# A change to a kernel

A Trainium2 kernel in raw Bass. Each change is traced through the code before it is run; then its result is given, and at the end why.

## The inputs

From the reference program:

~~~python
kernel_name = 'mk_adj_preln_d2_adj_r2_f7a256'
~~~

The reference program's inputs, by name, type and shape:

~~~text
x: float32 [4096, 512]
adj: float32 [4096, 4096]
L0_gnn_key: float32 [4096, 512]
L0_gnn_value: float32 [4096, 512]
L0_gnn_Wq: float32 [512, 512]
L0_gnn_bq: float32 [512]
L0_gnn_Wk: float32 [512, 512]
L0_gnn_bk: float32 [512]
L0_gnn_Wv: float32 [512, 512]
L0_gnn_bv: float32 [512]
L0_gnn_Wm: float32 [512, 512]
L0_gnn_bm: float32 [512]
L1_gnn_weight: float32 [512, 512]
L1_gnn_bias: float32 [512]
~~~

## The kernel

This version passes the check below. Parts that the changes do not touch are left out, as marked.

~~~python
import concourse.bass as bass
from concourse import mybir
F32 = mybir.dt.float32
F16 = mybir.dt.float16
BF16 = mybir.dt.bfloat16
I32 = mybir.dt.int32
ALU = mybir.AluOpType
ACT = mybir.ActivationFunctionType
AX_X = mybir.AxisListType.X
AX_XY = mybir.AxisListType.XY
RMAX = bass.bass_isa.ReduceOp.max
RADD = bass.bass_isa.ReduceOp.add
P = 128
N = 4096
D = 512
DB = D // P
NT = N // P
GT = 4
NG = NT // GT
CH = N // D
HC = CH // 2
SC = N // HC
# ... lines 23 to 33 left out
def wait_from(eng, sem, count):
    if not isinstance(count, int) or count > 0:
# ... lines 36 to 46 left out
def program(nc, x, adj, key, value, wq, bq, wk, bk, wv, bv, wm, bm, w1, b1, out):
    from contextlib import ExitStack
    ctx = ExitStack()
    with ctx:
# ... lines 51 to 54 left out
        q_scr = nc.dram_tensor("q_scr", (NT, P, 2 * DB * P), F16, kind="Internal").ap()
# ... lines 56 to 61 left out
        R = sb("work_region", [P, 18 * KB], F32)
# ... lines 63 to 85 left out
        tt = [view(R, 16 * n, 16, F32) for n in range(2)]
        phl = view(R, 32, 16, F16).rearrange("p (h m) -> p h m", h=2)
        p32 = view(R, 48, 8, F32).rearrange("p (b m) -> p b m", b=2)
        pT = view(R, 56, 4, F16).rearrange("p (b t h n) -> p b t h n", b=2, t=4, h=2)
        qT = [view(R, 64 + 2 * n, 2, F16).rearrange("p (h a n) -> p h a n", h=2, a=DB) for n in range(2)]
# ... lines 91 to 129 left out
        rsum = sb("rsum", [P, HC], F32)
        rmax = sb("rmax", [P, HC], F32)
        nbias = sb("nbias", [P, 4], F32)
        linv = sb("linv", [P, 4], F32)
# ... lines 134 to 149 left out
        w2_stored, w1_stored = sem("w2_stored"), sem("w1_stored")
# ... lines 151 to 153 left out
        var_made, std_made, xn_made, h_hi, h_lo, r_made = [sem(n) for n in (
            "var_made", "std_made", "xn_made", "h_hi", "h_lo", "r_made")]
        hT_made, q_product, q32_made, q_hi, q_lo, q_stored = [sem(n) for n in (
            "hT_made", "q_product", "q32_made", "q_hi", "q_lo", "q_stored")]
# ... lines 158 to 160 left out
        adj_in = [sem(f"adj_in{b}") for b in range(2)]
        q_in = [sem(f"q_in{b}") for b in range(2)]
        scores_full, scores_scaled, hidden_found, scores_masked, max_chunk, shift_made = [sem(s) for s in (
            "scores_full", "scores_scaled", "hidden_found", "scores_masked", "max_chunk", "shift_made")]
        exp_made, p_hi, p_lo, pT_made, pT_evacuated = sem("exp_made"), sem("p_hi"), sem("p_lo"), sem("pT_made"), sem("pT_evacuated")
        context_full, context_made, context_stored, dve_att = sem("context_full"), sem("context_made"), sem("context_stored"), sem("dve_att")
        sum_made, inverse_made, abs_made = sem("sum_made"), sem("inverse_made"), sem("abs_made")
# ... lines 168 to 184 left out
        def rows(t, n=1):
            return bass.ds(t * P, n * P)
        def group_rows(t, g):
            return t[bass.ds(g * (GT * P), GT * P), :].rearrange("(s p) d -> p s d", p=P)
        def idx(tile):
            return 2 * tile[0] + tile[1]
# ... lines 191 to 194 left out
        VALUES_AFTER = {(0, n): n for n in range(1, NG - 1)}
        VALUES_AFTER[1, 0] = NG - 1
# ... lines 197 to 219 left out
        def projection_steps(eng, step):
            def group(k):
                return (k // 2, k % 2) if 0 <= k < NG else None
            def plain(k):
                step(group(k + 1), group(k), group(k - 1), group(k - 2))
            for k in range(-1, 3):
                plain(k)
            with eng.Fori(1, NG // 2 - 1) as j:
                step((j + 1, 0), (j, 1), (j, 0), (j - 1, 1))
                step((j + 1, 1), (j + 1, 0), (j, 1), (j, 0))
            for k in range(NG - 1, NG + 1):
                plain(k)
        @block.sync
        def _(sp):
            sp.dma_start(wq_s, wq.rearrange("(a p) d -> p a d", p=P)).then_inc(wqk_in, 16)
            sp.dma_start(wk_s, wk.rearrange("(a p) d -> p a d", p=P)).then_inc(wqk_in, 16)
            with nc.allow_non_contiguous_dma(reason="three vectors of 512, once"):
                for n, v in enumerate((bq, bk, bv)):
                    sp.dma_start(bcol[:, n, :], v.rearrange("(a p) -> p a", p=P)).then_inc(bias_in, 16)
            sp.dma_start(xg[0], group_rows(x, 0)).then_inc(x_loaded[0], 16)
            sp.dma_start(wm_s, wm.rearrange("(a p) d -> p a d", p=P)).then_inc(wvm_in, 16)
            sp.dma_start(wv_s, wv.rearrange("(a p) d -> p a d", p=P)).then_inc(wvm_in, 16)
            sp.dma_start(bm_b, bm.rearrange("(a d) -> a d", a=1).to_broadcast([P, D])).then_inc(wvm_in, 16)
            def group_loads(k, b):
                if not isinstance(k, int) or k >= 2:
                    sp.wait_ge(hT_made, GT * (k - 1))
                    sp.wait_ge(r_made, k - 1)
                if not isinstance(k, int) or k:
                    sp.dma_start(xg[b], group_rows(x, k)).then_inc(x_loaded[b], 16)
                if not isinstance(k, int) or k >= 2:
                    sp.wait_ge(key_scanned, k - 1)
                sp.dma_start(key32[:, bass.ds(k * GT, GT), :], group_rows(key, k)).then_inc(key_loaded[b], 16)
                wait_from(sp, value_scanned, k)
                sp.dma_start(value_scan, group_rows(value, k)).then_inc(vscan_in, 16)
            def store_queries(k):
                sp.wait_ge(q_hi, DB * (k + 1))
                sp.wait_ge(q_lo, DB * (k + 1))
                sp.dma_start(q_scr[bass.ds(k * GT, GT)].rearrange("s p m -> p s m"),
                             qst.rearrange("p s h a n -> p s (h a n)")).then_inc(q_stored, 16)
            group_loads(0, 0)
            group_loads(1, 1)
            sp.wait_ge(weight_product, 2 * DB + 2)
            sp.dma_start(w1_s, w1.rearrange("(a p) d -> p a d", p=P)).then_inc(w1_in, 16)
            group_loads(2, 0)
            with sp.Fori(1, NG // 2 - 1) as j:
                group_loads(2 * j + 1, 1)
                store_queries(2 * j - 2)
                group_loads(2 * j + 2, 0)
                store_queries(2 * j - 1)
            group_loads(NG - 1, 1)
            store_queries(NG - 4)
            store_queries(NG - 3)
            def load_values(g):
# ... lines 273 to 292 stand in the diff
                    sp.wait_ge(value_lo, g - 2)
                load_values(g)
                if g == 3:
                    sp.wait_ge(q_product, NG * DB)
                    sp.dma_start(tt[1], adj[rows(1), :]).then_inc(adj_in[1], 16)
                    sp.dma_start(qT[1], q_scr[1].rearrange("p (h a n) -> p h a n", h=2, a=DB)).then_inc(q_in[1], 16)
            def store_context(t):
                sp.wait_ge(context_made, t + 1)
                sp.dma_start(o_scr[rows(t), :], o32).then_inc(context_stored, 16)
            def attention_loads(j, b):
                t = 2 * j + b
                sp.wait_ge(exp_made, HC * (t - 1))
                sp.dma_start(tt[b], adj[rows(t), :]).then_inc(adj_in[b], 16)
                sp.wait_ge(scores_full, CH * (t - 1))
                sp.dma_start(qT[b], q_scr[bass.ds(t, 1)].rearrange("o p (h a n) -> p (o h) a n", h=2, a=DB)).then_inc(q_in[b], 16)
            attention_loads(1, 0)
            with sp.Fori(1, NT // 2 - 1) as j:
                attention_loads(j, 1)
                store_context(2 * j - 2)
                attention_loads(j + 1, 0)
                store_context(2 * j - 1)
            attention_loads(NT // 2 - 1, 1)
            store_context(NT - 4)
            store_context(NT - 3)
            def load_context(g):
                wait_from(sp, o_hi, g)
                wait_from(sp, o_lo, g)
                sp.dma_start(o_in, group_rows(o_scr, g)).then_inc(o_loaded, 16)
            sp.wait_ge(exp_made, HC * (NT - 1))
            sp.wait_ge(context_stored, 16 * (NT - 2))
            load_context(0)
            sp.dma_start(xs[0], group_rows(x, 0)).then_inc(x4_loaded[0], 16)
            sp.wait_ge(exp_made, HC * NT)
            sp.wait_ge(w2_stored, 16)
            sp.wait_ge(w1_stored, 16)
            sp.dma_start(w2p.rearrange("p a h d -> p (a h d)"), w2_scr).then_inc(proj_w_in, 16)
            sp.dma_start(w1p.rearrange("p a h d -> p (a h d)"), w1_scr).then_inc(proj_w_in, 16)
            sp.dma_start(b1_b, b1.rearrange("(a d) -> a d", a=1).to_broadcast([P, D])).then_inc(proj_w_in, 16)
            store_context(NT - 2)
            load_context(1)
            sp.wait_ge(context_full, NT)
            sp.dma_start(xs[1], group_rows(x, 1)).then_inc(x4_loaded[1], 16)
            store_context(NT - 1)
            sp.wait_ge(context_stored, 16 * NT)
            load_context(2)
            def load_x(g, b):
                sp.wait_ge(h2_hi, g - 1)
                sp.wait_ge(h2_lo, g - 1)
                sp.dma_start(xs[b], group_rows(x, g)).then_inc(x4_loaded[b], 16)
            def store_x1(g):
                sp.wait_ge(x1b_made, GT * g + GT)
                sp.dma_start(group_rows(x1_scr, g), x1b).then_inc(x1b_stored, 16)
            store_x1(0)
# ... lines 346 to 359 left out
            sp.dma_start(tt[0], adj[rows(0), :]).then_inc(adj5_in[0], 16)
            store_x1(NG - 1)
            sp.wait_ge(support_full, NT)
            sp.dma_start(tt[1], adj[rows(1), :]).then_inc(adj5_in[1], 16)
            sp.wait_ge(x1b_stored, 16 * NG)
            for b in range(2):
                sp.dma_start(x1_in[b], x1_scr[rows(b), :]).then_inc(x1_loaded[b], 16)
            def store_out(t, b):
                sp.wait_ge(out_made, t + 1)
                sp.dma_start(out[rows(t), :], o_out[b]).then_inc(out_stored[b], 16)
            with sp.Fori(1, NT // 2) as j:
                for b in range(2):
# ... lines 372 to 374 left out
                    sp.dma_start(tt[b], adj[rows(t), :]).then_inc(adj5_in[b], 16)
                    store_out(t - 2, b)
                    sp.dma_start(x1_in[b], x1_scr[rows(t), :]).then_inc(x1_loaded[b], 16)
# ... lines 378 to 382 left out
            with sp.If(sp.value_load(flag[0:1, 0:1], min_val=0, max_val=1) > 0):
                def rest_traffic(t):
                    wait_from(sp, fix_stored, 16 * t)
                    sp.dma_start(tt[0], adj[rows(t), :]).then_inc(adj6_in, 16)
                    sp.dma_start(fix_in, out[rows(t), :]).then_inc(fix_loaded, 16)
                    sp.wait_ge(fix_made, t + 1)
                    sp.dma_start(out[rows(t), :], fix_out).then_inc(fix_stored, 16)
# ... lines 390 to 394 left out
        def _(pool):
# ... lines 396 to 404 left out
            def query_step(a, g, d):
# ... lines 406 to 408 left out
                if d:
                    for o in range(DB):
                        pool.wait_ge(q_hi, DB * idx(d) + o + 1)
                        pool.tensor_tensor(qst[:, :, 1, o, :], q32[:, o % 2, :].rearrange("p (s n) -> p s n", s=GT),
                                           qst[:, :, 0, o, :], ALU.subtract).then_inc(q_lo, 1)
# ... lines 414 to 418 left out
            def projection_step(a, g, d, e):
                if g:
                    k = idx(g)
                    if isinstance(k, int) and k == 0:
                        pool.wait_ge(context_full, NT)
                    wait_from(pool, x1b_stored, 16 * k)
                    for s in range(GT):
                        pool.wait_ge(x1_made, GT * k + s + 1)
                        pool.tensor_tensor(x1b[:, s, :], xs[g[1]][:, s, :], b1_b, ALU.add).then_inc(x1b_made, 1)
                if a:
                    pool.wait_ge(x4_loaded[a[1]], 16 * a[0] + 16)
                    for s in range(GT):
                        pool.tensor_tensor(xs[a[1]][:, s, :], xs[a[1]][:, s, :], b2_b[:], ALU.add).then_inc(xb_made, 1)
# ... lines 432 to 435 left out
        def _(pe):
# ... lines 437 to 461 left out
                    last = pe.matmul(to[:, DB:DB + 1], bkb[:, a, :], bcol[:, 0, a:a + 1],
                                     start=(a == 0), stop=(a == DB - 1))
                return last
            weight_item(columns)
            pe.wait_ge(wvm_in, 48)
            pe.wait_ge(ident_made, 3)
            for a in range(DB):
                def turned(to, a=a):
                    for e in range(DB):
                        last = pe.transpose(to[:, e * P:(e + 1) * P], wm_s[:, e, a * P:(a + 1) * P], ident32[:])
                    return last
                weight_item(turned)
            pe.wait_ge(weight_evacuated, item[0])
            for d in range(DB):
                weight_item(product(lambda a: wv_s[:, a, d * P:(d + 1) * P], lambda a: wmT[:, a, :]))
            weight_item(product(lambda a: bvb[:, a, :], lambda a: wmT[:, a, :]))
            pe.wait_ge(weight_evacuated, item[0])
            def query_products(d):
                k = idx(d)
                pe.wait_ge(h_hi, GT * (k + 1))
                pe.wait_ge(h_lo, GT * (k + 1))
                if isinstance(k, int) and k == 0:
                    pe.wait_ge(weight_hi, 1)
                    pe.wait_ge(weight_lo, 1)
                for o in range(DB):
                    if not isinstance(k, int) or k:
                        pe.wait_ge(q32_made, DB * k + o - 3)
                    n = 0
                    for lh, rh in ((0, 0), (0, 1), (1, 0)):
                        for a in range(DB):
                            last = pe.matmul(bank(4 + o), mhl[:, a, lh, o * P:(o + 1) * P], hT[d[1]][:, rh, a, :],
                                             start=(n == 0), stop=(n == 3 * DB - 1))
                            n += 1
                    last.then_inc(q_product, 1)
            def turn_x(g):
                k = idx(g)
                if not isinstance(k, int) or k:
                    pe.wait_ge(h_hi, GT * k)
                    pe.wait_ge(h_lo, GT * k)
                for s in range(GT):
                    pe.wait_ge(xn_made, GT * k + s + 1)
                    for a in range(DB):
                        last = pe.transpose(bank(s)[:, a * P:(a + 1) * P], xg[g[1]][:, s, a * P:(a + 1) * P], ident32[:])
                    last.then_inc(hT_made, 1)
            def query_step(a, g, d):
                if g:
                    turn_x(g)
                if d:
                    query_products(d)
            pair = group_steps(query_step)
            with pe.Fori(1, NG // 2 - 1) as j:
                pair(j)
            last_pair = NG // 2 - 1
            query_step((last_pair, 1), (last_pair, 0), (last_pair - 1, 1))
# ... lines 516 to 521 stand in the diff
                    for a in range(DB):
                        last = pe.transpose(key_bank(t)[:, a * P:(a + 1) * P], key32[:, t, a * P:(a + 1) * P], ident32[:])
                    last.then_inc(keyT_made, 1)
            pe.wait_ge(key_scanned, NG)
            pe.wait_ge(h_hi, NG * GT)
# ... lines 527 to 533 stand in the diff
                pe.wait_ge(p_lo, HC * t + g // 2 + 1)
                if g >= 2 or not isinstance(t, int) or t:
                    pe.wait_ge(pT_evacuated, TG * t + g)
                to = bank16(4 + g % 2)
                for m in range(4):
                    for h in range(2):
                        last = pe.transpose(to[:, 2 * m + h, :], phl[:, h, (4 * g + m) * P:(4 * g + m + 1) * P], ident16[:])
                last.then_inc(pT_made, 1)
            def context_products(t, g):
                pe.wait_ge(pT_evacuated, TG * t + g + 1)
                for m in range(4):
                    for i, (lh, rh) in enumerate(((0, 0), (0, 1), (1, 0))):
                        last = pe.matmul(bank(6), pT[:, g % 2, m, lh, :], VV[:, 4 * g + m, rh, :],
                                         start=(g == 0 and m == 0 and i == 0), stop=(g == TG - 1 and m == 3 and i == 2))
                return last
            def attention_step(s, c):
                if s:
                    t = idx(s)
                    pe.wait_ge(q_in[s[1]], 16 * s[0] + 16)
                    for n in range(CH):
                        if not c:
                            if n + 2 < NG:
                                turn_keys(n + 2)
                            pe.wait_ge(key_hi, GT * (n + 1))
                            pe.wait_ge(key_lo, GT * (n + 1))
                        if c and n == CH - 1:
                            p_transposes(idx(c), 0)
                        if n >= 4 or c:
                            pe.wait_ge(scores_scaled, CH * t + n - 3)
                        i = 0
                        for lh, rh in ((0, 0), (0, 1), (1, 0)):
                            for a in range(DB):
                                last = pe.matmul(bank(n % 4), qT[s[1]][:, lh, a, :], KT[:, rh, a, n * D:(n + 1) * D],
                                                 start=(i == 0), stop=(i == 3 * DB - 1))
                                i += 1
                        last.then_inc(scores_full, 1)
                elif c:
                    p_transposes(idx(c), 0)
                if c:
                    t = idx(c)
                    wait_from(pe, context_made, t)
                    if isinstance(t, int) and t == 0:
                        pe.wait_ge(value_hi, NG)
                        pe.wait_ge(value_lo, NG)
                    for g in range(TG):
                        if g + 1 < TG:
                            p_transposes(t, g + 1)
                        last = context_products(t, g)
                    last.then_inc(context_full, 1)
            attention_steps(pe, attention_step)
            pe.wait_ge(proj_w_in, 48)
            def turn(first, src, g, s, evacuated, made):
                if s >= 2 or not isinstance(g, int) or g:
# ... lines 587 to 592 left out
            def group_product(first, left, w, g, s, taken, full):
                if s >= 2 or not isinstance(g, int) or g:
# ... lines 595 to 646 left out
            def adj_transposes(t, b, g):
                if g == 0:
                    pe.wait_ge(adj_rounded, t + 1)
                if g >= 2 or not isinstance(t, int) or t:
# ... lines 651 to 662 left out
            def conv_tile(t, b):
                if not isinstance(t, int) or t > 1:
# ... lines 665 to 682 left out
            with pe.If(pe.value_load(flag[0:1, 0:1], min_val=0, max_val=1) > 0):
                pe.wait_ge(sup32_made, 1)
                pe.wait_ge(out_made, NT)
                def rest_tile(t):
                    pe.wait_ge(rest_made, t + 1)
                    wait_from(pe, fix_made, t)
                    for q in range(8):
                        wait_from(pe, restT_evacuated, 8 * t + q)
                        for m in range(4):
                            last = pe.transpose(bank(4)[:, m * P:(m + 1) * P], tt[1][:, (4 * q + m) * P:(4 * q + m + 1) * P], ident32[:])
# ... lines 693 to 702 left out
        def _(act):
# ... lines 704 to 718 left out
                act.wait_ge(weight_product, n + 1)
                act.copy(home, bank(n % 8)[:, 0:home.shape[1]]).then_inc(weight_evacuated, 1)
                if n == 2 * DB + 1:
                    act.wait_ge(scales_made, 1)
                    act.wait_ge(weight_evacuated, n + 1)
                    act.activation(mhl[:, :, 0, :], m32, ACT.Copy, scale=col(G_M)).then_inc(weight_hi, 1)
            def upper_h(g):
                for s in range(GT):
                    act.wait_ge(hT_made, GT * idx(g) + s + 1)
                    act.activation(hT[g[1]][:, 0, :, s * P:(s + 1) * P], bank(s).rearrange("p (a n) -> p a n", a=DB),
                                   ACT.Relu).then_inc(h_hi, 1)
            def query(d, o):
                k = idx(d)
                act.wait_ge(q_product, DB * k + o + 1)
                if o >= 2 or not isinstance(k, int) or k:
                    act.wait_ge(q_hi, DB * k + o - 1)
                    act.wait_ge(q_lo, DB * k + o - 1)
                act.activation(q32[:, o % 2, :], bank(4 + o), ACT.Identity, bias=cq[:, o:o + 1],
                               scale=col(S_Q)).then_inc(q32_made, 1)
                act.wait_ge(q32_made, DB * k + o + 1)
                if o == 0:
                    wait_from(act, q_stored, 16 * k)
                act.copy(qst[:, :, 0, o, :], q32[:, o % 2, :].rearrange("p (s n) -> p s n", s=GT)).then_inc(q_hi, 1)
            def ahead_in_loop(a):
                return not isinstance(a[0], int) or a[0] > 0
            def query_step(a, g, d):
                if g:
                    upper_h(g)
                if d:
                    query(d, 0)
                if a and ahead_in_loop(a):
                    root(a)
                if d:
                    query(d, 1)
                if a and ahead_in_loop(a):
                    normalise(a)
                if d:
                    query(d, 2)
                    query(d, 3)
            pair = group_steps(query_step)
            with act.Fori(1, NG // 2 - 1) as j:
                pair(j)
            last_pair = NG // 2 - 1
            query_step((last_pair, 1), (last_pair, 0), (last_pair - 1, 1))
            query_step(None, (last_pair, 1), (last_pair, 0))
            act.wait_ge(scales_made, 2)
            for w, g, staged in ((w232, G_W2, w2hl), (w1_s, G_W1, w1hl)):
                act.activation(staged[:, :, 0, :], w, ACT.Copy, scale=col(g)).then_inc(weight_hi, 1)
            def upper_keys(g):
                for t in range(GT * g, GT * g + GT):
                    act.wait_ge(keyT_made, t + 1)
                    act.activation(KT[:, 0, :, t * P:(t + 1) * P], key_bank(t).rearrange("p (a n) -> p a n", a=DB),
                                   ACT.Copy, scale=col(G_K)).then_inc(key_hi, 1)
            def upper_values(g):
# ... lines 773 to 785 stand in the diff
                act.copy(pT[:, g % 2], bank16(4 + g % 2).rearrange("p (t h) n -> p t h n", h=2)).then_inc(pT_evacuated, 1)
            def attention_step(s, c):
                def magnitudes(n):
                    t = idx(s)
                    act.wait_ge(scores_scaled, CH * t + 2 * n + 2)
                    if n >= 2:
                        act.wait_ge(scores_masked, HC * t + n - 1)
                    elif c:
                        act.wait_ge(p_lo, HC * t)
                    else:
                        act.wait_ge(value_lo, 1)
                    act.activation(p32[:, n % 2, :], tt[s[1]][:, n * SC:(n + 1) * SC], ACT.Abs).then_inc(abs_made, 1)
                def exponentials(n):
                    t = idx(s)
                    if n == 0:
                        act.wait_ge(shift_made, t + 1)
                    if n >= 2:
                        act.wait_ge(p_lo, HC * t + n - 1)
                    act.activation(p32[:, n % 2, :], tt[s[1]][:, n * SC:(n + 1) * SC], ACT.Exp,
                                   bias=nbias[:, 2:3], scale=col(I_G), accum_out=rsum[:, n:n + 1]).then_inc(exp_made, 1)
                def upper_parts(n):
                    t = idx(s)
                    act.wait_ge(exp_made, HC * t + n + 1)
                    if not c:
                        act.wait_ge(value_lo, NG - 1)
                    if c:
                        act.wait_ge(pT_made, TG * idx(c) + 2 * n + 2)
                    act.copy(phl[:, 0, n * SC:(n + 1) * SC], p32[:, n % 2, :]).then_inc(p_hi, 1)
                if s and not c:
                    for n in range(CH):
                        if n + 2 < NG:
                            upper_keys(n + 2)
                        if (0, n) in VALUES_AFTER:
                            upper_values(VALUES_AFTER[0, n])
                        if n % 2 and n < CH - 1:
                            magnitudes(n // 2)
                elif s:
                    if isinstance(s[0], int) and idx(s) == 1:
                        upper_values(VALUES_AFTER[1, 0])
                    for n in range(HC - 1):
                        magnitudes(n)
                if c:
                    if isinstance(c[0], int) and idx(c) == 0:
                        act.wait_ge(value_lo, NG)
                    take_pT(idx(c), 0)
                if s:
                    magnitudes(HC - 1)
                if c:
                    take_pT(idx(c), 1)
                for g in range(2, TG):
                    if c:
                        take_pT(idx(c), g)
                    if s and g % 2 == 0:
                        exponentials(g // 2 - 1)
                    if s and g % 2:
                        upper_parts(g // 2 - 1)
                if s:
                    exponentials(HC - 1)
                    upper_parts(HC - 1)
            attention_steps(act, attention_step)
            def take_turned(to, g, s, bank0, made, evacuated):
                act.wait_ge(made, GT * g + s + 1)
                act.copy(to[:, s], bank16(bank0 + s % 2).rearrange("p (h a) n -> p h a n", h=2)).then_inc(evacuated, 1)
            def support_upper(e, s):
                t = GT * idx(e) + s
                act.wait_ge(support_full, t + 1)
                act.activation(SUP[:, bass.ds(t, 1), 0, :].rearrange("p t d -> p (t d)"), bank(6 + s % 2), ACT.Copy,
                               scale=SUPPORT_SCALE).then_inc(support_hi, 1)
            def projection_step(a, g, d, e):
                def take_o(s):
                    if a:
                        take_turned(oT, idx(a), s, 0, oT_made, oT_evacuated)
                def take_h2(s):
                    if d:
                        take_turned(h2T, idx(d), s, 2, h2T_made, h2T_evacuated)
                if a:
                    act.wait_ge(o_loaded, 16 * idx(a) + 16)
                    wait_from(act, oT_made, GT * idx(a))
                    act.copy(ohl[:, 0], o_in).then_inc(o_hi, 1)
                if d:
                    act.wait_ge(xn4_made, GT * idx(d) + GT)
                    wait_from(act, h2T_made, GT * idx(d))
                    act.activation(h2hl[:, 0], xs[d[1]], ACT.Relu).then_inc(h2_hi, 1)
                for s in range(3):
                    take_o(s)
                if g:
                    act.wait_ge(var4_made, idx(g) + 1)
                    act.activation(rs[:], mv[:, :, 1], ACT.Sqrt).then_inc(std4_made, 1)
                if e:
                    support_upper(e, 0)
                take_o(3)
                for s in range(3):
                    if e:
                        support_upper(e, s + 1)
                    take_h2(s)
                take_h2(3)
            act.wait_ge(p_lo, HC * NT)
            projection_steps(act, projection_step)
            projection_step(None, None, None, (NG // 2 - 1, 1))
            def take_aT(t):
                for g in range(4):
                    act.wait_ge(aT_made, 4 * t + g + 1)
                    act.copy(aT[:, g % 2], bank16(4 + g % 2, BF16)).then_inc(aT_evacuated, 1)
# ... lines 889 to 897 left out
        def _(dve):
# ... lines 899 to 906 left out
            def powers_below(first, last, scales):
# ... lines 908 to 912 left out
                own.mark(dve.reciprocal(gmx[:, first:last], fl[:, first:last]))
# ... lines 914 to 917 left out
            def layernorm(a, base):
                X = xg[a[1]]
# ... lines 920 to 930 left out
                dve.tensor_scalar(mv[:, :, 1], mv[:, :, 1], EPS, None, ALU.add).then_inc(var_made, 1)
            def norm_scales(a):
                dve.wait_ge(std_made, idx(a) + 1)
                own.mark(dve.reciprocal(rs[:], rs[:]))
# ... lines 935 to 946 left out
            def row_terms(g):
# ... lines 948 to 952 left out
                last.then_inc(r_made, 1)
            def lower_h(g):
                for s in range(GT):
                    dve.wait_ge(h_hi, GT * idx(g) + s + 1)
                    dve.scalar_tensor_tensor(hT[g[1]][:, 1, :, s * P:(s + 1) * P], bank(s).rearrange("p (a n) -> p a n", a=DB), 0.0,
                                             hT[g[1]][:, 0, :, s * P:(s + 1) * P], ALU.max, ALU.subtract).then_inc(h_lo, 1)
# ... lines 959 to 963 left out
            dve.tensor_reduce(mx[:, 1:2], cs[:, 0:DB], AX_X, ALU.max, apply_absolute_value=True).then_inc(maxima_made, 1)
            dve.wait_ge(maxima_shared, 1)
            own.mark(dve.tensor_scalar(sc[:, R0:R0 + 1], gmx[:, 0:1], float(D), gmx[:, 1:2], ALU.mult, ALU.add))
# ... lines 967 to 975 left out
            for a in range(DB):
                last = dve.scalar_tensor_tensor(mhl[:, a, 1, :], m32[:, a, :], col(G_M), mhl[:, a, 0, :], ALU.mult, ALU.subtract)
# ... lines 978 to 1000 left out
            last_pair = NG // 2 - 1
            query_step((last_pair, 1), (last_pair, 0), (last_pair - 1, 1))
            own.rebase(BASE2 + PER2 * NG)
            row_terms((last_pair, 1))
            dve.wait_ge(key_scanned, NG)
            dve.wait_ge(value_scanned, NG)
            dve.wait_ge(weight_evacuated, 15)
            dve.wait_ge(w1_in, 16)
            dve.wait_ge(wvm_in, 48)
            own.mark(dve.tensor_tensor(b2_b[:], b2_b[:], bm_b, ALU.add))
            for n, w in ((4, w232), (5, w1_s)):
                own.mark(dve.tensor_reduce(mx[:, n:n + 1], w, AX_XY, ALU.max, apply_absolute_value=True))
            dve.tensor_reduce(mx[:, 2:4], kmx[:], AX_X, ALU.max).then_inc(maxima_made, 1)
            lower_h((last_pair, 1))
            dve.wait_ge(maxima_shared, 2)
            powers_below(2, 6, G_K)
            own.mark(dve.tensor_scalar(col(G_QK), col(G_Q), col(G_K), None, ALU.mult))
            own.settle()
            own.mark(dve.tensor_scalar(col(S_R), col(G_QK), 1.0 / H_SCALE, None, ALU.mult))
            own.mark(dve.tensor_scalar(col(R0), cs[:, DB:DB + 1], col(G_QK), None, ALU.mult))
            own.mark(dve.tensor_scalar(col(G_ALL), col(G_QK), SCORE_DIV, None, ALU.mult))
            own.settle()
            own.mark(dve.reciprocal(col(I_G), col(G_ALL)))
            own.mark(dve.tensor_scalar(col(THR), col(G_ALL), NEAR_ZERO, None, ALU.mult))
            own.mark(dve.tensor_scalar(col(BIG), col(G_ALL), MASKED, None, ALU.mult))
            own.mark(dve.tensor_scalar(col(I_O), fl[:, 3:4], TOP ** -2, fl[:, 4:5], ALU.mult, ALU.mult))
            own.mark(dve.tensor_scalar(col(I_S), fl[:, 5:6], D / TOP, None, ALU.mult))
            own.settle()
            dve.wait_ge(r_made, NG)
            dve.tensor_scalar(r_s[:], r_s[:], col(S_R), col(R0), ALU.mult, ALU.add).then_inc(scales_made, 1)
            dve.wait_ge(scales_made, 2)
            for n, (w, g, staged) in enumerate(((w232, G_W2, w2hl), (w1_s, G_W1, w1hl))):
                dve.wait_ge(weight_hi, n + 2)
                dve.scalar_tensor_tensor(staged[:, :, 1, :], w, col(g), staged[:, :, 0, :], ALU.mult, ALU.subtract).then_inc(weight_lo, 1)
            def lower_keys(g):
                for t in range(GT * g, GT * g + GT):
                    dve.wait_ge(key_hi, t + 1)
                    dve.scalar_tensor_tensor(KT[:, 1, :, t * P:(t + 1) * P], key_bank(t).rearrange("p (a n) -> p a n", a=DB),
                                             col(G_K), KT[:, 0, :, t * P:(t + 1) * P], ALU.mult, ALU.subtract).then_inc(key_lo, 1)
            def lower_values(g):
                dve.wait_ge(value_hi, g + 1)
                dve.scalar_tensor_tensor(VV[:, g * GT:(g + 1) * GT, 1, :], value_homes[value_home(g)], col(G_V),
                                         VV[:, g * GT:(g + 1) * GT, 0, :], ALU.mult, ALU.subtract).then_inc(value_lo, 1)
            lower_keys(0)
            lower_values(0)
            lower_keys(1)
            att = Chain(dve, dve_att)
            def mask_chunk(t, T, m):
                wide = T[:, m * SC:(m + 1) * SC]
                dve.wait_ge(abs_made, HC * t + m + 1)
                dve.tensor_scalar(p32[:, m % 2, :], p32[:, m % 2, :], col(THR), col(BIG),
                                  ALU.is_lt, ALU.mult).then_inc(hidden_found, 1)
                dve.wait_ge(hidden_found, HC * t + m + 1)
# ... lines 1054 to 1063 stand in the diff
                            lower_keys(n + 2)
                        dve.wait_ge(scores_full, CH * t + n + 1)
                        chunk = T[:, n * D:(n + 1) * D]
                        dve.scalar_tensor_tensor(chunk, bank(n % 4), r_s[:, bass.ds(t, 1)], chunk,
# ... lines 1068 to 1076 stand in the diff
                    att.settle()
# ... lines 1078 to 1098 stand in the diff
            PER4 = 5
            def support_lower(e, s):
                t = GT * idx(e) + s
                dve.wait_ge(support_hi, t + 1)
                home = SUP[:, bass.ds(t, 1)]
                dve.scalar_tensor_tensor(home[:, :, 1, :].rearrange("p t d -> p (t d)"), bank(6 + s % 2), SUPPORT_SCALE,
                                         home[:, :, 0, :].rearrange("p t d -> p (t d)"), ALU.mult, ALU.subtract).then_inc(support_lo, 1)
            def projection_step(a, g, d, e):
                def first_x1(s):
                    k, X = idx(g), xs[g[1]]
                    if s == 0:
                        dve.wait_ge(xb_made, GT * k + GT)
                    dve.wait_ge(proj_full, GT * k + s + 1)
                    dve.scalar_tensor_tensor(X[:, s, :], bank(4 + s % 2), col(I_O), X[:, s, :],
                                             ALU.mult, ALU.add).then_inc(x1_made, 1)
                def statistics(s):
                    dve.wait_ge(x1_made, GT * idx(g) + s + 1)
                    return dve.bn_stats(stats[:, s, :], xs[g[1]][:, s, :])
                if a:
                    dve.wait_ge(o_hi, idx(a) + 1)
                    dve.tensor_tensor(ohl[:, 1], o_in, ohl[:, 0], ALU.subtract).then_inc(o_lo, 1)
                if g:
                    first_x1(0)
                    first_x1(1)
                    statistics(0)
                if d:
                    dve.wait_ge(h2_hi, idx(d) + 1)
                    dve.scalar_tensor_tensor(h2hl[:, 1].rearrange("p s d -> p (s d)"), xs[d[1]].rearrange("p s d -> p (s d)"), 0.0,
                                             h2hl[:, 0].rearrange("p s d -> p (s d)"), ALU.max, ALU.subtract).then_inc(h2_lo, 1)
                if g:
                    k, X = idx(g), xs[g[1]]
                    proj.rebase(PER4 * k)
                    first_x1(2)
                    statistics(1)
                    statistics(2)
                    first_x1(3)
                    proj.mark(statistics(3))
                    proj.settle()
                    proj.mark(dve.memset(rs[:], 0.0))
                    for s in range(GT):
                        last = dve.bn_aggr(mv[:, s, :], stats[:, s, :])
                    proj.mark(last)
                    proj.settle()
                    dve.tensor_scalar(mv[:, :, 1], mv[:, :, 1], EPS, None, ALU.add).then_inc(var4_made, 1)
                    dve.wait_ge(std4_made, k + 1)
                    proj.mark(dve.reciprocal(rs[:], rs[:]))
                    proj.settle()
                    proj.mark(dve.tensor_scalar(rs[:], rs[:], H_SCALE, None, ALU.mult))
                    proj.settle()
                    dve.wait_ge(x1b_made, GT * k + GT)
                    for s in range(GT):
                        dve.tensor_scalar(X[:, s, :], X[:, s, :], mv[:, s, 0:1], rs[:, s:s + 1],
                                          ALU.subtract, ALU.mult).then_inc(xn4_made, 1)
# ... lines 1152 to 1156 left out
            def conv_round(j, b):
                t = 2 * j + b
                dve.wait_ge(adj5_in[b], 16 * j + 16)
                if not isinstance(j, int) or t:
                    dve.wait_ge(aT_made, 4 * t - 4)
                wait_from(dve, adj_compared, t)
                dve.tensor_copy(a_bf[:, b, :], tt[b]).then_inc(adj_rounded, 1)
            def conv_compare(j, b):
                t = 2 * j + b
                dve.wait_ge(adj_rounded, t + 1)
                dve.scalar_tensor_tensor(unequal, tt[b], 0.0, a_bf[:, b, :], ALU.add, ALU.not_equal,
# ... lines 1168 to 1171 left out
            def conv_out(j, b):
# ... lines 1173 to 1176 left out
                dve.scalar_tensor_tensor(o_out[b], bank(6 + b), col(I_S), x1_in[b], ALU.mult, ALU.add).then_inc(out_made, 1)
# ... lines 1178 to 1194 left out
            dve.tensor_reduce(miss2[:, 0:1], miss[:], AX_X, ALU.add).then_inc(misses_summed, 1)
# ... lines 1196 to 1198 left out
            with dve.If(dve.value_load(flag[0:1, 0:1], min_val=0, max_val=1) > 0):
                dve.tensor_tensor(sup32, SUP[:, :, 0, :], SUP[:, :, 1, :], ALU.add).then_inc(sup32_made, 1)
                def rest_step(t):
                    dve.wait_ge(adj6_in, 16 * t + 16)
                    dve.tensor_copy(a_bf[:, 0, :], tt[0]).then_inc(rounded6, 1)
                    dve.wait_ge(rounded6, t + 1)
                    dve.tensor_tensor(tt[1], tt[0], a_bf[:, 0, :], ALU.subtract).then_inc(rest_made, 1)
# ... lines 1206 to 1208 left out
                    dve.scalar_tensor_tensor(fix_out, bank(6), col(I_S), fix_in, ALU.mult, ALU.add).then_inc(fix_made, 1)
# ... lines 1210 to 1212 left out
_INS = ["x", "adj", "L0_gnn_key", "L0_gnn_value", "L0_gnn_Wq", "L0_gnn_bq", "L0_gnn_Wk", "L0_gnn_bk",
# ... lines 1214 to 1229 left out
~~~

## The check

Each version is built for the chip and then run in the instruction-level simulator with its race detector on. The run must end, and the outputs must be finite and agree with the reference within bounds. A version can fail by a data race, a semaphore race, a deadlock, NaN or inf, wrong values, a read of memory that it has not written, or a refusal by the build. The simulator fills memory that was never written with NaN and refuses most reads of bytes that still belong to an earlier tile.

## Change 1, to the kernel above

~~~diff
--- before.py
+++ after.py
@@ -273,20 +273,21 @@
                 sp.dma_start(value_homes[value_home(g)], group_rows(value, g)).then_inc(value_loaded[value_home(g)], 16)
             sp.wait_ge(value_scanned, NG)
             load_values(0)
+            sp.wait_ge(hT_made, NG * GT)
+            sp.wait_ge(r_made, NG)
+            sp.dma_start(tt[0], adj[rows(0), :]).then_inc(adj_in[0], 16)
             store_queries(NG - 2)
             for n, (home, staged, stored) in enumerate(((w2_scr, w2hl, w2_stored), (w1_scr, w1hl, w1_stored))):
                 sp.wait_ge(weight_hi, n + 2)
                 sp.wait_ge(weight_lo, n + 2)
                 sp.dma_start(home, staged.rearrange("p a h d -> p (a h d)")).then_inc(stored, 16)
+            sp.wait_ge(w1_stored, 16)
+            sp.wait_ge(q_stored, 16 * (NG - 1))
+            sp.dma_start(qT[0], q_scr[0].rearrange("p (h a n) -> p h a n", h=2, a=DB)).then_inc(q_in[0], 16)
             sp.wait_ge(w2_stored, 16)
             load_values(1)
-            sp.wait_ge(hT_made, NG * GT)
-            sp.wait_ge(r_made, NG)
-            sp.dma_start(tt[0], adj[rows(0), :]).then_inc(adj_in[0], 16)
             store_queries(NG - 1)
             sp.wait_ge(q_stored, 16 * NG)
-            sp.wait_ge(w1_stored, 16)
-            sp.dma_start(qT[0], q_scr[0].rearrange("p (h a n) -> p h a n", h=2, a=DB)).then_inc(q_in[0], 16)
             for g in range(2, NG):
                 if g >= 4:
                     sp.wait_ge(value_hi, g - 2)
@@ -516,6 +517,8 @@
             query_step(None, (last_pair, 1), (last_pair, 0))
             def turn_keys(g):
                 for t in range(GT * g, GT * g + GT):
+                    if g == 1:
+                        pe.wait_ge(q32_made, (NG - 1) * DB + t - GT + 1)
                     if g >= 2:
                         pe.wait_ge(key_hi, t - 3)
                         pe.wait_ge(key_lo, t - 3)
@@ -527,7 +530,6 @@
             pe.wait_ge(h_lo, NG * GT)
             turn_keys(0)
             query_products((last_pair, 1))
-            pe.wait_ge(q32_made, NG * DB)
             turn_keys(1)
             def p_transposes(t, g):
                 pe.wait_ge(p_hi, HC * t + g // 2 + 1)
@@ -773,13 +775,15 @@
                 home = value_home(g)
                 act.wait_ge(value_loaded[home], 16 * ((g - 1) // 3 if g else 0) + 16)
                 act.activation(VV[:, g * GT:(g + 1) * GT, 0, :], value_homes[home], ACT.Copy, scale=col(G_V)).then_inc(value_hi, 1)
+            query((last_pair, 1), 0)
+            query((last_pair, 1), 1)
             act.wait_ge(weight_hi, 3)
             act.wait_ge(weight_lo, 3)
             act.wait_ge(q_product, DB * (NG - 1))
             upper_keys(0)
+            query((last_pair, 1), 2)
+            query((last_pair, 1), 3)
             upper_values(0)
-            for o in range(DB):
-                query((last_pair, 1), o)
             upper_keys(1)
             def take_pT(t, g):
                 act.wait_ge(pT_made, TG * t + g + 1)
@@ -1054,10 +1058,22 @@
                 dve.tensor_tensor(wide, wide, p32[:, m % 2, :], ALU.add).then_inc(scores_masked, 1)
                 dve.wait_ge(scores_masked, HC * t + m + 1)
                 dve.tensor_reduce(rmax[:, m:m + 1], wide, AX_X, ALU.max).then_inc(max_chunk, 1)
+            def lower_probs(t, m):
+                dve.wait_ge(p_hi, HC * t + m + 1)
+                dve.tensor_tensor(phl[:, 1, m * SC:(m + 1) * SC], p32[:, m % 2, :],
+                                  phl[:, 0, m * SC:(m + 1) * SC], ALU.subtract).then_inc(p_lo, 1)
+            FIRST_SPLIT_AFTER = {2: 0, 3: 1, 5: 2, 6: 3}
+            def inverse_of_sum(t):
+                dve.wait_ge(exp_made, HC * t + HC)
+                dve.tensor_reduce(linv[:, 0:1], rsum[:], AX_X, ALU.add).then_inc(sum_made, 1)
+                dve.wait_ge(sum_made, t + 1)
+                dve.reciprocal(linv[:, 1:2], linv[:, 0:1]).then_inc(inverse_made, 1)
+                dve.wait_ge(inverse_made, t + 1)
             def attention_step(s, c):
                 if s:
                     t = idx(s)
                     T = tt[s[1]]
+                    second = isinstance(t, int) and t == 1
                     dve.wait_ge(adj_in[s[1]], 16 * s[0] + 16)
                     for n in range(CH):
                         if not c and n + 2 < NG:
@@ -1068,9 +1084,14 @@
                                                  ALU.add, ALU.mult).then_inc(scores_scaled, 1)
                         if isinstance(t, int) and (t, n) in VALUES_AFTER:
                             lower_values(VALUES_AFTER[t, n])
-                        if n % 2 == 0 and n:
+                        if second and n in FIRST_SPLIT_AFTER:
+                            lower_probs(0, FIRST_SPLIT_AFTER[n])
+                        if n % 2 == 0 and n and not second:
                             mask_chunk(t, T, n // 2 - 1)
-                    mask_chunk(t, T, HC - 1)
+                    if second:
+                        inverse_of_sum(0)
+                    for m in range(0 if second else HC - 1, HC):
+                        mask_chunk(t, T, m)
                     dve.wait_ge(max_chunk, HC * t + HC)
                     att.rebase(2 * t)
                     att.mark(dve.tensor_reduce(nbias[:, 0:1], rmax[:], AX_X, ALU.max))
@@ -1078,21 +1099,15 @@
                     att.mark(dve.tensor_scalar(nbias[:, 1:2], nbias[:, 0:1], col(I_G), -1.0, ALU.mult, ALU.mult))
                     att.settle()
                     dve.tensor_scalar(nbias[:, 2:3], nbias[:, 1:2], P_SHIFT, None, ALU.add).then_inc(shift_made, 1)
-                if s:
+                if s and c:
                     for m in range(HC):
-                        dve.wait_ge(p_hi, HC * t + m + 1)
-                        dve.tensor_tensor(phl[:, 1, m * SC:(m + 1) * SC], p32[:, m % 2, :],
-                                          phl[:, 0, m * SC:(m + 1) * SC], ALU.subtract).then_inc(p_lo, 1)
+                        lower_probs(idx(s), m)
                 if c:
                     dve.wait_ge(context_full, idx(c) + 1)
                     wait_from(dve, context_stored, 16 * idx(c))
                     dve.tensor_scalar(o32, bank(6), linv[:, 1:2], None, ALU.mult).then_inc(context_made, 1)
-                if s:
-                    dve.wait_ge(exp_made, HC * t + HC)
-                    dve.tensor_reduce(linv[:, 0:1], rsum[:], AX_X, ALU.add).then_inc(sum_made, 1)
-                    dve.wait_ge(sum_made, t + 1)
-                    dve.reciprocal(linv[:, 1:2], linv[:, 0:1]).then_inc(inverse_made, 1)
-                    dve.wait_ge(inverse_made, t + 1)
+                if s and c:
+                    inverse_of_sum(idx(s))
             attention_steps(dve, attention_step)
             dve.wait_ge(proj_w_in, 48)
             proj = Chain(dve, dve_proj)
~~~

### Trace

1. The diff, hunk by hunk.
- SP: the `tt[0]` load moves before `store_queries(NG - 2)`. The `qT[0]` load moves before `load_values(1)`, with the `q_stored` wait at 16*(NG-1).
- PE: the single `q32_made` wait of NG*DB becomes one wait per tile in `turn_keys(1)` (PSUM banks).
- ACT: the four queries of group 7 move around `upper_keys(0)` and `upper_values(0)`.
- DVE, first: `lower_probs`, `FIRST_SPLIT_AFTER`, `inverse_of_sum` and `second` are defined (`phl`, `p32`, `rsum`, `linv`, `p_lo`).
- DVE, second: at t = 1 the splits of tile 0 go between score chunks, and the masks are delayed.
- DVE, third: splits and inverse at the end of a step now need `s and c`.

Constants: DB=4, NT=32, GT=4, NG=8, CH=8, HC=4, SC=1024.

2. SP, `tt[0]`. `sp.wait_ge(hT_made, NG * GT)` (32) and `sp.wait_ge(r_made, NG)` (8) travel with the load. They are the pair that `group_loads` uses to free an `xg` buffer. `tt[0]` is R at 0..16 KB, and the two `xg` groups are 8 KB each; the layout of `xg` is in left-out lines. Can 32 be reached before store 6 is issued? PE's `turn_x` of group 7 needs `h_hi` and `h_lo` at 28. ACT's `query` of group 6 needs `q_stored` at 96, which stores 0..5 give, all issued earlier. `row_terms` of group 7 stands on DVE before `lower_h` of group 7 and before the scale work. The printed waits name nothing behind store 6, so SP proceeds.

3. SP, `qT[0]`. It reads `q_scr[0]`, part of the store of group 0. Stores 0..6 have been issued at that point and store 7 has not, so `q_stored` at 112 needs all seven to be complete. The Trainium skill's DMA page warns that DMAs sharing a semaphore can fill a partial count; here the count equals everything issued, so no partial mix meets it. The `w1_stored` wait comes along. `q_stored` at 128 still precedes the value loads of groups 2 and up. The occupant of R at 64..66 KB is in left-out lines; the code's own guard for it, `w1_stored`, is kept.

4. PE, `turn_keys(1)`. For t=4 the wait is 28+4-4+1 = 29, and for t=7 it is 32. `query_products` fills `bank(4 + o)` and ACT's `q32_made` number 29+o marks that bank read. If `key_bank(t)` is bank 4 + t%4 for t≥4, as the t-3 waits for g≥2 suggest, each tile waits for precisely its own bank; the definition is left out. The last tile still waits for 32, so everything after `turn_keys(1)` is ordered as it was.

5. ACT, queries. `query(7,0)` waits for `q_product` 29 and `q_stored` 112. PE produces 29 after `turn_keys(0)`, which needs no ACT work newer than `h_hi` 32. Store 6 gives 112 by step 2. `query(7,2)` needs `q_hi` and `q_lo` at 29, from `query(7,0)` and Pool. `upper_keys(0)` still follows `weight_hi` 3, `weight_lo` 3 and `q_product` 28. `upper_keys(0)` needs `keyT_made` 1..4, issued before the products. Nothing circular appears in this stretch.

6. DVE, step t=0 (s=(0,0), no c). Scores 0..7 are scaled, masks 0..3 done and `shift_made` reaches 1. The tail is now under `if s and c:`, so no `p_lo` is produced and the step ends with `p_lo` = 0. `lower_probs` holds the only printed increment of `p_lo`, so the first one must come from step t=1.

7. ACT, step t=0. `upper_values` runs for groups 1..6 through `VALUES_AFTER = {(0, n): n for n in range(1, NG - 1)}`; with group 0 that puts `value_hi` at 7. Then come `exponentials(0)`, `upper_parts(0)` (`value_lo` ≥ 7, which DVE's groups 0..6 give), `exponentials(1)` and `upper_parts(1)`. At g=6 comes `exponentials(2)`: `act.wait_ge(p_lo, HC * t + n - 1)` is `p_lo` ≥ 1. ACT stands there until DVE has done `lower_probs(0, 0)`.

8. DVE, step t=1. It needs `adj_in[1]` at 16, loaded by SP at g == 3. Chunk n=0 is scaled after `scores_full` 9; PE can supply it, since its n=0 wait is `scores_scaled` ≥ 5. Next is `if isinstance(t, int) and (t, n) in VALUES_AFTER:`. The key (1,0) is present, from `VALUES_AFTER[1, 0] = NG - 1`, so `lower_values(7)` runs: `dve.wait_ge(value_hi, g + 1)` is `value_hi` ≥ 8. `lower_probs(0, 0)` comes only after n=2.

9. Who raises `value_hi` to 8? Only ACT's `upper_values(VALUES_AFTER[1, 0])`, under `elif s:` with `idx(s) == 1`. That is the start of ACT's step t=1, after all of step t=0, including `exponentials(2)`. ACT's queue is strict FIFO by the Trainium skill's PSUM page, so the later instruction cannot pass. The cycle is: ACT at `p_lo` ≥ 1 (value 0), DVE at `value_hi` ≥ 8 (value 7).

10. Could another path break it? `attention_steps` is left out, but `idx(s) == 1` occurs with c=(0,0), and DVE itself consumes tile 0 in the branch t=1, so step 0 precedes step 1 on both engines. Pool and SP raise neither semaphore in printed lines. In the earlier code the four `p_lo` increments closed DVE's step 0, before `lower_values(7)`, so this loop did not exist.

11. Remaining places. `inverse_of_sum(0)` writes `linv` before `context_made` of tile 0, and `inverse_of_sum(1)` after it, which is the needed order. Delaying the masks fits ACT's `magnitudes(0)` wait for `p_lo` ≥ 4, since `lower_probs(0, 3)` precedes the masks. `second` is false for a loop variable, so later tiles keep their old order.

12. Weighing. The SP, PE and ACT moves close on their waits. The cycle of steps 7 to 9 is met on every schedule, with two constant thresholds neither side can reach. The forecast is a hang early in the second attention tile, with DVE on `value_hi` and ACT on `p_lo`.

Verdict before the run: it deadlocks (chance of passing: 3 in 100).

### Result

The version deadlocked.

~~~text
DeadlockException: Deadlock detected!
simulate(): machine quiescent with 54 timeline(s) still parked — deadlock:
  core 0 I-1713: parked on SemWait { wait: SyncWait { sync_type: semaphore, id: 151, ant_name: Some("scores_scaled"), wait_mode: sem_ge_imm, wait_value: Some(10), wait_reg: None }, receive_overhead_ns: 29 }
  core 0 I-1731: parked on D
~~~

## Trying a fix

Step 9 found this fault. The message's `scores_scaled` 10 is PE's wait before chunk 5 of tile 1 (8+5-3); DVE, stopped in `lower_values(7)` after chunk 0, left the count at 9. The line naming the second wait, I-1731, is cut. Group 7's lower half must follow the splits.

~~~diff
--- before.py
+++ after.py
@@ -1083,5 +1083,5 @@
                         dve.scalar_tensor_tensor(chunk, bank(n % 4), r_s[:, bass.ds(t, 1)], chunk,
                                                  ALU.add, ALU.mult).then_inc(scores_scaled, 1)
-                        if isinstance(t, int) and (t, n) in VALUES_AFTER:
+                        if not second and isinstance(t, int) and (t, n) in VALUES_AFTER:
                             lower_values(VALUES_AFTER[t, n])
                         if second and n in FIRST_SPLIT_AFTER:
@@ -1090,4 +1090,5 @@
                             mask_chunk(t, T, n // 2 - 1)
                     if second:
+                        lower_values(VALUES_AFTER[1, 0])
                         inverse_of_sum(0)
                     for m in range(0 if second else HC - 1, HC):
~~~

Splits 0 and 1 release ACT's exponentials 2 and 3, so ACT reaches `upper_values(7)` and `value_hi` 8. The printed readers of `value_lo` 8 are `take_pT` of tile 0, after `magnitudes(2)`, and PE's context products, after all scores; both still find it in time. The masks need no later value. The main risk is a race from the early loads or bank waits, which rest on left-out layouts and which the deadlock may have hidden. Chance of passing: 88 in 100.

The patched version passed the check.

The run confirms that `lower_values(7)` after all eight score chunks, hence after the four splits of tile 0, ends the deadlock; no race hidden behind it showed. The try's "must follow the splits" is stricter than the printed waits ask: before `upper_values(7)` ACT waits for `p_lo` ≥ 1 and then ≥ 2, so only splits 0 and 1 have to stand before `lower_values(7)`; that shorter order was not run. The patch cures the fault and leaves the early loads, bank waits and interleaved splits in place, none of them tested alone. It gives up only the place of the group 7 split among the score chunks. The patched version was not run on a chip.

## Why change 1 failed

The deciding rule is in-order issue: ACT and DVE queues are strict FIFO by the Trainium skill's PSUM page, so neither the eighth `value_hi` nor the first `p_lo` can pass the wait in front of it. Before the change, the four `p_lo` increments stood under `if s:` in DVE's first step, ahead of `lower_values(7)`. A chip would hang on the same waits (not run).

The trace in hindsight. The forecast was right. Step 9 decided it, joining step 7's `p_lo` ≥ 1 to step 8's `value_hi` ≥ 8.

Step 5's "needs no ACT work newer than `h_hi` 32" holds for `turn_keys(0)` but not for product 29. Product 29 waits for `q32_made` ≥ 28 + 0 - 3 = 25, which `query` of group 6 makes after `upper_h` of group 7. That work still precedes `query(7,0)` on ACT, so no cycle arises.

Steps 2, 3 and 4 rested partly on left-out layouts, and step 10 on the left-out `attention_steps`. The patched version leaves the SP, PE and query moves in place and completes, which settles those doubts for the simulator only.

To carry over. When a change defers a producer to a later step of an in-order engine, list the waits that now stand before it there, and check that their increments do not depend, directly or through the queues and waits of other engines, on a wait for the deferred semaphore.
